# A change to a kernel

A Trainium2 kernel in raw Bass. Each change is traced through the code before it is run; then its result is given, and at the end why.

## The kernel

This version passes the check below. Parts that the changes do not touch are left out, as marked.

~~~python
import concourse.bass as bass
from concourse import mybir
from contextlib import ExitStack
P = 128
class Chain:
    def __init__(self, engine, semaphore):
        self.engine, self.semaphore, self.count, self.step = engine, semaphore, 0, None
    def __call__(self, instruction):
        self.mark(instruction)
        self.wait()
    def mark(self, instruction):
        instruction.then_inc(self.semaphore, 1)
        self.count += 1
    def wait(self, but=0):
# ... lines 15 to 20 left out
def gps_layer(nc, x, src, dst, gnn_w1, gnn_b1, gnn_w2, gnn_b2, gnn_a, wqkv, wout, bout,
              gamma, beta, wr, br, ffn_w1, ffn_b1, ffn_w2, ffn_b2, out):
    f32, i32, f16 = mybir.dt.float32, mybir.dt.int32, mybir.dt.float16
    u16, u32 = mybir.dt.uint16, mybir.dt.uint32
    ALU, ACT, AX = mybir.AluOpType, mybir.ActivationFunctionType, mybir.AxisListType
    DVE = mybir.EngineType.DVE
    ds = bass.ds
    N, F = x.shape
    E = src.shape[0]
    KT = F // P
    NB = -(-N // P)
    LAST = N - (NB - 1) * P
    COLS, REST = E // P, E % P
    U = 16
    EC = -(-(COLS + 1) // U) * U
    NC = -(-((E + NB * (P - 1)) // P) // U) * U
# ... lines 37 to 40 left out
    SW = 64
# ... lines 42 to 45 left out
    HALF = P // 2
    NH = (NB + 1) // 2
    IB = 4
    FC = F + 1
    RING = 16
# ... lines 51 to 58 left out
    OH = 8
    NO_CHUNK = 2048
    R7 = 7
    NR7 = NB // R7
    PART_OF = (0, 0, 0, 1, 1, 2, 2)
    PART = (3, 2, 2)
    HEADS, DH = 8, 64
    INNER = HEADS * DH
    PAIRS = INNER // P
    EPS = 1e-5
    NE, D, H = ffn_w1.shape
    HT = H // P
    G = 4
# ... lines 72 to 80 stand in the diff
    ctx = ExitStack()
    with ctx:
        def sb(name, shape, dt):
            return ctx.enter_context(nc.sbuf_tensor(name, shape, dt))
        def sem(name):
            return ctx.enter_context(nc.semaphore(name))
        def dram(name, shape, dt=f32):
            return nc.dram_tensor(name, shape, dt).ap()
        ctx.enter_context(nc.allow_non_contiguous_dma("the last column of edges"))
        PS = ctx.enter_context(nc.psum_tensor("PS", [P, 8, 512], f32))
        tables = [dram(f"table{p}", (NB * P, F)) for p in range(4)]
        blk_dram = [dram(f"blk_dram{o}", (P, NW), i32) for o in range(2)]
# ... lines 93 to 99 left out
        ye_d = dram("ye_d", (2 * NB * P + NCE * P, F))
        scattered_d = dram("scattered_d", (P * NC, 1), i32)
        skip_d = dram("skip_d", (NB * P, F))
        accs = [sb(f"acc{n}", [P, NB, FC], f32) for n in range(2)]
# ... lines 104 to 107 left out
        idx = [sb(f"idx{o}", [P, NC + U], i32) for o in range(2)]
        dl = [sb(f"dl{o}", [P, NC + U], f16) for o in range(2)]
        blk_row = [sb(f"blk_row{o}", [1, P * NW], i32) for o in range(2)]
        iota_c = sb("iota_c", [P, NC], f16)
        iota_f = sb("iota_f", [P, P], f32)
        iota_h = sb("iota_h", [P, P], f16)
        iota_1 = sb("iota_1", [P, P], f16)
# ... lines 115 to 119 left out
        z16 = sb("z16", [P, P], f16)
# ... lines 121 to 124 left out
        def carve(base, sizes):
            views, at = {}, 0
            for name, (shape, dt) in sizes.items():
                n = 1
                for s in shape:
                    n *= s
                words = -(-n * (2 if dt in (f16, u16) else 4) // 4)
                v = base[:, at:at + words]
                if dt is not f32:
                    v = v.bitcast(dt)
                if len(shape) == 2:
                    v = v.rearrange("p (a b) -> p a b", b=shape[1])
                if len(shape) == 3:
                    v = v.rearrange("p (a b c) -> p a b c", b=shape[1], c=shape[2])
                views[name] = v
                at += words
            assert at <= base.shape[1], (at, base.shape)
            return views
        acc_flat = [a[:, :, :].rearrange("p b f -> p (b f)") for a in accs]
        gbuf_flat = gbuf[:, :, :].rearrange("p b f -> p (b f)")
# ... lines 145 to 160 left out
        ohc, ohs = [ring0["ohc"], ring1["ohc"]], [ring0["ohs"], ring1["ohs"]]
        r.update(r1)
        edges, key16, pos, ti, row_of = (r[k] for k in ("edges", "key16", "pos", "ti", "row_of"))
# ... lines 164 to 167 left out
        ohv = r["ohv"].rearrange("p (k f) n -> p k f n", f=2)
        small = sb("small", [P, 8, SW], f32)
        nch, endc, first, mean_c, rstd_c, var_c, tmp_c = (small[:, k, :] for k in range(7))
        nega = small[:, 7, 0:1]
        stats7, mv7 = sb("stats7", [P, R7, 6], f32), sb("mv7", [P, R7, 2], f32)
        nch_i = sb("nch_i", [P, 2], i32)
        bw = sb("bw", [P, NW], f32)
        bw_i = sb("bw_i", [P, NW], i32)
        x_sb = acc_flat[1][:, 0:NB * F].rearrange("p (b f) -> p b f", f=F)
        ln = carve(acc_flat[0], {
            "xn": ((R7, F), f32), "xt": ((R7, F), f32), "t1": ((R7, F), f32), "mv": ((NB, 2), f32),
            "w1": ((KT, F), f32), "wkv": ((KT * 2 * INNER,), f32), "woutT": ((PAIRS * F,), f32),
            "place": ((SC_FROM * U,), i32), "edge": ((SC_FROM * U,), i32),
            "mask": ((MR, EC), f16), "carry": ((EC,), f16), "behind": ((P,), f16), "spread": ((NB - 1 + P,), f16),
            "blocks_before": ((P,), f16), "blocks_upto": ((SW,), f16), "nch_b": ((P,), f16)})
        behind, spread, blocks_before, blocks_upto, nch_b = (
            ln[k] for k in ("behind", "spread", "blocks_before", "blocks_upto", "nch_b"))
        mx = carve(region, {
# ... lines 186 to 189 left out
        negative = [region[:, at:at + R7 * F].rearrange("p (b f) -> p b f", f=F)
                    for at in (0, KT * 2 * INNER + 2 * PAIRS * F)]
        raw = carve(gbuf_flat, {"wkv": ((2 * PAIRS, F), f32), "wout": ((KT, INNER), f32)})
        fr = carve(region, {"w1": ((NE, KT, H), f32), "b2r": ((NE, F), f32), "w2g": ((KT, F), f32),
                            "gb": ((2, KT), f32), "wr": ((KT, NE), f32), "br": ((NE,), f32),
                            "skip": ((G, F), f32), "resid": ((G, F), f32)})
        fa_ = carve(acc_flat[0], {"w2": ((NE, HT, F), f32), "b1r": ((NE, H), f32), "shift": ((KT, P), f32)})
        fg = carve(gbuf_flat, {"gT": ((KT, G * P), f32), "xh": ((2, G * F), f32), "xft": ((KT, G * P), f32)})
        fo = carve(ohg_flat, {"skip": ((G, F), f32), "resid": ((G, F), f32)})
        skips, resids = [fo["skip"], fr["skip"]], [fo["resid"], fr["resid"]]
        xh = [fg["xh"][:, n, :].rearrange("p (b f) -> p b f", f=F) for n in range(2)]
        NK = 2 * NB
        fs = sb("fs", [P, 800], f32)
# ... lines 203 to 217 stand in the diff
        s_pad, s_const, s_raw = sem("s_pad"), sem("s_const"), sem("s_raw")
        s_edges, s_x, s_w, s_vec = sem("s_edges"), sem("s_x"), sem("s_w"), sem("s_vec")
        s_dve, s_pool = sem("s_dve"), sem("s_pool")
        s_bw = [sem(f"s_bw{o}") for o in range(2)]
        s_mask, s_hist, s_nch, s_first, s_carry, s_rank, s_put = [
            sem(n) for n in ("s_mask", "s_hist", "s_nch", "s_first", "s_carry", "s_rank", "s_put")]
        s_bwd, s_bwr = [[sem(f"{n}{o}") for o in range(2)] for n in ("s_bwd", "s_bwr")]
        s_oh, s_ohs, s_sorted, s_idx = [[sem(f"{n}{o}") for o in range(2)] for n in ("s_oh", "s_ohs", "s_sorted", "s_idx")]
        s_used = sem("s_used")
        s_stat, s_sd, s_ln, s_xn, s_xtc, s_t1c, s_xpad = [
            sem(n) for n in ("s_stat", "s_sd", "s_ln", "s_xn", "s_xtc", "s_t1c", "s_xpad")]
        s_lnd = [sem(f"s_lnd{n}") for n in range(3)]
        s_g = [sem(f"s_g{k}") for k in range(U // IB)]
        s_ohg, s_mm, s_acc = [[sem(f"{n}_{p}") for p in range(4)] for n in ("s_ohg", "s_mm", "s_acc")]
        s_zero, s_fin, s_tab = sem("s_zero"), sem("s_fin"), sem("s_tab")
        s_empty, s_emptied, s_places, s_scattered = [sem(n) for n in ("s_empty", "s_emptied", "s_places", "s_scattered")]
        s_sc = [sem(f"s_sc{h}") for h in range(2)]
        s_hz, s_hr = sem("s_hz"), sem("s_hr")
        s_wkv, s_wkvc, s_xtl, s_kv, s_sq, s_var, s_sdv, s_kn, s_dots = [
            sem(n) for n in ("s_wkv", "s_wkvc", "s_xtl", "s_kv", "s_sq", "s_var", "s_sdv", "s_kn", "s_dots")]
        s_dz, s_dcp, s_pp, s_ppc, s_gm, s_gmc = [sem(n) for n in ("s_dz", "s_dcp", "s_pp", "s_ppc", "s_gm", "s_gmc")]
        s_sl, s_mix, s_res, s_st = [sem(n) for n in ("s_sl", "s_mix", "s_res", "s_st")]
# ... lines 240 to 250 stand in the diff
        sort_from = (SC_FROM, 0)
        N_CONST = 14
        XG0 = 4 * TURNS * IB * 16
        N_VEC = 4 * 16
        N_FW = 9 * 16
        def chunk_sum(p, k):
            j = k % banked(p)
            return PS[:, 4 + j, 0:FC] if p < 2 else PS[:, 4 + j // 2, (j % 2) * F:(j % 2 + 1) * F]
        def rows(d, b, n=1):
            return d[ds(b * P, n * P), :].rearrange("(b p) f -> p b f", p=P)
        def by_group(engine, first, second, third, link=None, links=0):
# ... lines 262 to 264 left out
            with engine.Fori(0, (NG - 2) // 2) as i:
# ... lines 266 to 279 left out
        def settle(engine):
            engine.sem_inc(s_settled, 1)
        block = ctx.enter_context(nc.Block())
        @block.sync
        def _(sp):
            sp.wait_ge(s_pad, 2)
            for n, e in enumerate((dst, src)):
# ... lines 287 to 292 left out
            for n, v in enumerate((gnn_b1, bout, gnn_b2)):
                sp.dma_start(vecs[:, n, :], v.unsqueeze(0).broadcast_to([P, F])).then_inc(s_vec, 16)
            sp.dma_start(a_col[:, :], gnn_a.unsqueeze(0).broadcast_to([P, 1])).then_inc(s_vec, 16)
# ... lines 296 to 322 left out
            def store_table(p):
                for n in range(NR7):
                    sp.wait_ge(s_fin, p * NR7 + n + 1)
                    sp.dma_start(rows(tables[p + 1], n * R7, R7), accs[p % 2][:, n * R7:(n + 1) * R7, 0:F]).then_inc(s_tab, 16)
# ... lines 327 to 333 left out
            with sp.Fori(0, NB) as i:
                sp.wait_ge(s_kv, i + 1)
                settle(sp)
                sp.dma_start(mx["xt"], xt_d[ds(i * P, P), :].rearrange("p (k n) -> p k n", k=KT)).then_inc(s_xtl, 16)
            store_table(1)
            sp.wait_ge(s_gm, 1)
            with sp.Fori(0, NB) as i:
                sp.dma_start(mx["xt"], xt_d[ds(i * P, P), :].rearrange("p (k n) -> p k n", k=KT)).then_inc(s_sl, 16)
                sp.dma_start(mx["xb"], xpad_d[ds(i * P, P), :]).then_inc(s_sl, 16)
                sp.dma_start(mx["xnb"], xn_d[ds(i * P, P), :]).then_inc(s_sl, 16)
                sp.wait_ge(s_res, i + 2)
                settle(sp)
                sp.dma_start(resid_d[ds(i * P, P), :], mx["rs"]).then_inc(s_st, 16)
                sp.dma_start(skip_d[ds(i * P, P), :], mx["sk"]).then_inc(s_st, 16)
# ... lines 348 to 352 left out
            sp.dma_start(fr["b2r"], ffn_b2.rearrange("(a e) f -> a e f", a=1).broadcast_to([P, NE, F])).then_inc(s_fw, 16)
            sp.dma_start(fr["wr"], wr.rearrange("(k p) e -> p k e", p=P)).then_inc(s_fw, 16)
            for n, v in enumerate((gamma, beta)):
                sp.dma_start(fr["gb"][:, n, :], v.rearrange("(k p) -> p k", p=P)).then_inc(s_fw, 16)
            sp.dma_start(fr["br"], br.unsqueeze(0).broadcast_to([P, NE])).then_inc(s_fw, 16)
            sp.wait_ge(s_tab, 48 * NR7)
            sp.dma_start(fa_["w2"], ffn_w2.rearrange("e (t p) f -> p e t f", p=P)).then_inc(s_fw, 16)
            sp.dma_start(fa_["b1r"], ffn_b1.rearrange("(a e) f -> a e f", a=1).broadcast_to([P, NE, H])).then_inc(s_fw, 16)
# ... lines 361 to 366 left out
            def store(q, par, n):
                sp.wait_ge(s_xf, q + 1)
                settle(sp)
                sp.dma_start(rows(xf_d, q * G, n), xh[par][:, 0:n, :]).then_inc(s_xfd, 16)
                sp.wait_ge(s_xfd, (q + 1) * 16)
                sp.sem_inc(s_xfree, 1)
            sp.sem_inc(s_xfree, 2)
            sp.wait_ge(s_fin, 3 * NR7 + 1)
            by_group(sp, load, lambda q, par, n: None, store)
            sp.sem_inc(s_yfreed, ER)
            with sp.Fori(0, NCE // ER) as i:
                for k in range(ER):
                    sp.wait_ge(s_ys[k], i * 16 + 16)
# ... lines 380 to 385 stand in the diff
                if q >= 2:
                    sp.wait_ge(s_add, q - 1)
                sp.dma_start(yl[q % 2][0:m, 0:n, :, :], ye_d[q * G * 2 * P:q * G * 2 * P + n * 2 * m, :].rearrange("(b p j) f -> p b j f", p=m, j=2)).then_inc(s_yl[q % 2], 16)
            sp.wait_ge(s_xpad, 16)
        @block.gpsimd
        def _(pool):
            link = Chain(pool, s_pool)
            gp = nc.gpsimd
            gp.memset(edges, NB * P).then_inc(s_pad, 1)
            gp.memset(x_sb[:, NB - 1, :], 0.0).then_inc(s_pad, 1)
            gp.memset(scattered, 0).then_inc(s_empty, 1)
            def iota(t, n, base, mult):
                return gp.iota(t, pattern=[[1, n]], base=base, channel_multiplier=mult, allow_small_or_imprecise_dtypes=True)
            iota(iota_f[:, :], P, 0, 0).then_inc(s_const, 1)
            iota(iota_h[:, :], P, 0, 0).then_inc(s_const, 1)
            iota(iota_1[:, :], P, 1, 0).then_inc(s_const, 1)
            iota(iota_c[:, :], NC, 0, 0).then_inc(s_const, 1)
            iota(iota_w[:, :], NW, 0, NW).then_inc(s_const, 1)
            gp.memset(ones[:, :], 1.0).then_inc(s_const, 1)
            gp.memset(z16[:, :], 0.0).then_inc(s_const, 1)
            link(gp.memset(lower[:, :], 1.0))
            link(gp.affine_select(out=lower[:, :], in_=lower[:, :], compare_op=ALU.is_gt, fill=0.0, base=0,
                                  pattern=[[1, P]], channel_multiplier=-1))
            link(gp.memset(ident[:, :], 0.0))
            gp.affine_select(out=ident[:, :], in_=ident[:, :], compare_op=ALU.not_equal, fill=1.0, base=0,
                             pattern=[[-1, P]], channel_multiplier=1).then_inc(s_const, 1)
            link(gp.memset(behind[:, :], -1.0))
            gp.affine_select(out=behind[:, :], in_=behind[:, :], compare_op=ALU.is_ge, fill=0.0, base=0,
                             pattern=[[-1, P]], channel_multiplier=1).then_inc(s_const, 1)
            link(gp.memset(spread[:, :], 0.0))
            link(gp.memset(spread[:, NB - 1:NB], 1.0))
            gp.memset(spread[:, NB - 1 + HALF:NB + HALF], 1.0).then_inc(s_const, 1)
            link(gp.memset(blocks_before[:, 0:HALF], 1.0))
            link(gp.memset(blocks_before[:, HALF:P], 0.0))
            gp.affine_select(out=blocks_before[:, 0:HALF], in_=blocks_before[:, 0:HALF], compare_op=ALU.is_gt, fill=0.0, base=0,
                             pattern=[[1, HALF]], channel_multiplier=-1).then_inc(s_const, 1)
            link(gp.memset(blocks_upto[:, :], 1.0))
            gp.affine_select(out=blocks_upto[:, :], in_=blocks_upto[:, :], compare_op=ALU.is_ge, fill=0.0, base=0,
                             pattern=[[1, SW]], channel_multiplier=-1).then_inc(s_const, 1)
            link(gp.memset(row_of[:, :, :], 0.0))
            link(gp.affine_select(out=row_of[:, :, :], in_=row_of[:, :, :], compare_op=ALU.not_equal, fill=float(P), base=0,
                                  pattern=[[-1, NB], [0, P]], channel_multiplier=1))
            gp.affine_select(out=row_of[:, :, :], in_=row_of[:, :, :], compare_op=ALU.not_equal, fill=1.0, base=-HALF,
                             pattern=[[-1, NB], [0, P]], channel_multiplier=1).then_inc(s_const, 1)
# ... lines 430 to 435 left out
            gp.affine_select(out=sm["pad"], in_=sm["pad"], compare_op=ALU.is_gt, fill=float(NE), base=LAST,
                             pattern=[[0, 1]], channel_multiplier=-1).then_inc(s_const, 1)
            def memset_acc(p):
                gp.memset(accs[p % 2][:, :, :], 0.0).then_inc(s_zero, 1)
            def gather_pass(p):
                pool.wait_ge(s_idx[p % 2], 1)
                for c in range(NC):
                    pool.wait_ge(s_acc[p], c + 1)
                    gp.indirect_dma_start(gbuf[:, c % U, 0:F], None, tables[p],
                                          bass.IndirectOffsetOnAxis(idx[p % 2][:, c:c + 1], 0)).then_inc(s_g[c % U // IB], 16)
            def scatter(i, h):
                if i:
                    pool.wait_ge(s_sc[h], i * (U * 16))
                for c in range((2 * i + h) * U, (2 * i + h + 1) * U):
                    gp.indirect_dma_start(scattered_d, bass.IndirectOffsetOnAxis(ln["place"][:, c:c + 1], 0),
                                          ln["edge"][:, c:c + 1], None).then_inc(s_sc[h], 16)
            pool.wait_ge(s_wkvc, 2)
            gp.memset(gbuf[:, :, F:FC], 1.0).then_inc(s_zero, 1)
# ... lines 454 to 464 left out
            memset_acc(0)
            gather_pass(0)
            pool.wait_ge(s_idx[1], 1)
            memset_acc(1)
            pool.wait_ge(s_tab, 16 * NR7)
            gather_pass(1)
            memset_acc(2)
            pool.wait_ge(s_tab, 32 * NR7)
            gather_pass(2)
            memset_acc(3)
# ... lines 475 to 487 stand in the diff
            def gather(k, count):
                pool.wait_ge(s_it, count)
                settle(pool)
                gp.indirect_dma_start(fe["xg"][:, k, :], None, xf_d, bass.IndirectOffsetOnAxis(sm["tokb"][:, k:k + 1], 0)).then_inc(s_g[k], 16)
            pool.wait_ge(s_ready, 1)
            pool.wait_ge(s_xfree, 2 + NG + 1)
            for k in range(ER):
                gather(k, k + 1)
# ... lines 496 to 502 stand in the diff
        def _(act):
            A = nc.scalar.activation
            act.dma_start(raw["wkv"], wqkv[INNER:3 * INNER, :].rearrange("(q p) c -> p q c", p=P)).then_inc(s_raw, 16)
            act.dma_start(raw["wout"], wout.rearrange("(k p) h -> p k h", p=P)).then_inc(s_raw, 16)
            act.wait_ge(s_wkv, 1)
            A(ln["wkv"], PS[:, 0:4, :].rearrange("p a b -> p (a b)"), ACT.Copy).then_inc(s_wkvc, 1)
            A(ln["woutT"], PS[:, 4:6, :].rearrange("p a b -> p (a b)"), ACT.Copy).then_inc(s_wkvc, 1)
            act.wait_ge(s_stat, 1)
            act.activation(tmp_c[:, 0:NB], var_c[:, 0:NB], ACT.Sqrt).then_inc(s_sd, 1)
            act.wait_ge(s_ln, 1)
            def normalized(b):
# ... lines 514 to 516 left out
                A(ln["xn"][:, b % R7, :], x_sb[:, b, :], ACT.Identity,
                  bias=mean_c[:, b:b + 1], scale=rstd_c[:, b:b + 1]).then_inc(s_xn, 1)
            normalized(0)
            for b in range(NB + 2):
# ... lines 521 to 523 left out
                if b >= 2:
                    A(ln["t1"][:, (b - 2) % R7, :], PS[:, 6 + b % 2, 0:F], ACT.Copy).then_inc(s_t1c, 1)
                if b < NB:
                    A(ln["xt"][:, b % R7, :], PS[:, 4 + b % 2, 0:F], ACT.Copy).then_inc(s_xtc, 1)
            def sort_column(o, i, k):
                c = i * U + k
                act.wait_ge(s_oh[o], (i - sort_from[o]) * U + (k + 1))
                A(ohv[:, k % RING, 0, :], ohs[o][:, k % RING, :], ACT.Copy, scale=field_a[o][:, ds(c, 1)])
                A(ohv[:, k % RING, 1, :], ohs[o][:, k % RING, :], ACT.Copy, scale=field_b[o][:, ds(c, 1)]).then_inc(s_ohs[o], 1)
# ... lines 533 to 547 left out
            def with_kv(i, k):
                if k == 7:
                    act.wait_ge(s_kv, i + 2)
                    A(mx["sq"].rearrange("p h d -> p (h d)"), PS[:, 0:2, :].rearrange("p a b -> p (a b)"), ACT.Square).then_inc(s_sq, 1)
                if k == 10:
                    act.wait_ge(s_var, i + 1)
                    A(mx["ss"][:, 1, :], mx["ss"][:, 0, :], ACT.Sqrt).then_inc(s_sdv, 1)
            turns(0, NB, with_kv)
            for n in range(NR7):
# ... lines 557 to 561 left out
                A(a, a, ACT.Relu).then_inc(s_hr, 1)
# ... lines 563 to 570 left out
            A(mx["pp"].rearrange("p a b -> p (a b)"), PS[:, 0:2, :].rearrange("p a b -> p (a b)"), ACT.Copy).then_inc(s_ppc, 1)
            act.wait_ge(s_gm, 1)
            A(gmat[:, :, :].rearrange("p a b -> p (a b)"), PS[:, 3, :], ACT.Copy, scale=1.0 / N).then_inc(s_gmc, 1)
# ... lines 574 to 582 left out
            turns(FOLD, FOLD + NE, fold_gamma)
            def act_first(q, par, n):
                act.wait_ge(s_gt, q + 1)
                A(fg["gT"][:, :, 0:n * P], PS[:, 0:2, 0:n * P], ACT.Copy).then_inc(s_gtc, 1)
            def act_second(q, par, n):
# ... lines 588 to 591 left out
                A(low, accs[1][:, ds(q * G, n), 0:F], ACT.Relu, scale=-1.0).then_inc(s_d1, 1)
                act.wait_ge(s_v1, q * 2 + 1)
                A(sm["rstd"][:, 1, 0:n], sm["rstd"][:, 0, 0:n], ACT.Sqrt).then_inc(s_d1, 1)
                act.wait_ge(s_v1, q * 2 + 2)
                settle(act)
                for j in range(n):
                    m = A(low[:, j, :], accs[1][:, ds(q * G + j, 1), 0:F].rearrange("p a f -> p (a f)"), ACT.Identity,
                          bias=sm["rstd"][:, 4, j:j + 1], scale=sm["rstd"][:, 2, j:j + 1])
                m.then_inc(s_xf, 1)
            def act_third(q, par, n):
                act.wait_ge(s_xft, q + 1)
                A(fg["xft"][:, :, 0:n * P], PS[:, 6:8, 0:n * P], ACT.Copy).then_inc(s_xftc, 1)
            by_group(act, act_first, act_second, act_third)
            act.wait_ge(s_ed, 1)
            A(fb_["w"][:, 1, :], fb_["w"][:, 0, :], ACT.Exp).then_inc(s_ex, 1)
            def copy_x(k, count):
                act.wait_ge(s_t1e, count)
                A(xT[:, k % 2, :], PS[:, k % 2, 0:F], ACT.Copy).then_inc(s_c1, 1)
            def gelu(k, count):
                act.wait_ge(s_b1, count)
                A(fe["h"][:, k % 2, :], fe["h"][:, k % 2, :], ACT.Gelu).then_inc(s_ge, 1)
            act.wait_ge(s_ready, 1)
            copy_x(0, 1)
            gelu(0, 1)
            copy_x(1, 2)
            with act.Fori(0, NCE // ER) as i:
                for k in range(ER):
                    act.wait_ge(s_t2, i * ER + (k + 1))
# ... lines 620 to 627 stand in the diff
                    act.dma_start(rows(out, q * G, G), accs[1][:, q * G:(q + 1) * G, 0:F]).then_inc(s_od, 16)
                else:
                    act.dma_start(out[q * G * P:N, :], accs[1][0:LAST, q * G, 0:F]).then_inc(s_od, 16)
            act.wait_ge(s_od, 16 * (NG + 1))
        @block.vector
        def _(dve):
            link = Chain(dve, s_dve)
            V = nc.vector
            TS, TT, STT = V.tensor_scalar, V.tensor_tensor, V.scalar_tensor_tensor
            def newton(s, v, r, s2, steps=range(5)):
                for step in steps:
# ... lines 639 to 641 left out
                    if step == 1:
                        link.mark(TT(r, v, r, ALU.mult))
                    if step == 2:
                        link.mark(TT(s2, s, r, ALU.add))
                    if step == 3:
                        link.mark(TS(s2, s2, 0.5, None, ALU.mult))
                    if step == 4:
                        link.mark(V.reciprocal(r, s2))
            def keys(o):
                link(TS(ti[:, 0, :], edges[:, o, :], 7, None, ALU.logical_shift_right))
                link(V.tensor_copy(key16, ti[:, 0, :]))
            def block_mask(b):
                TS(ln["mask"][:, b % MR, :], key16, float(b), None, ALU.is_equal).then_inc(s_mask, 1)
# ... lines 655 to 659 left out
            def carries(o):
                dve.wait_ge(s_hist, (o + 1) * NH)
                link(V.tensor_tensor_scan(pos[:, 0:HE], PS[:, 0, 0:HE], iota_c[:, 0:HE], 0.0, ALU.add, ALU.bypass))
                link(V.tensor_tensor_scan(pos[:, HE:EC], PS[:, 1, 0:HE], iota_c[:, 0:HE], pos[:, HE - 1:HE], ALU.add, ALU.bypass))
# ... lines 664 to 667 left out
                TS(nch_b[:, :], ones[:, :], nch[:, 0:1], None, ALU.mult).then_inc(s_nch, 1)
# ... lines 669 to 674 left out
                TS(ln["carry"], ti[:, 1, :], first[:, 0:1], None, ALU.add).then_inc(s_carry, 1)
# ... lines 676 to 692 left out
            def chunk_numbers(o):
# ... lines 694 to 696 left out
                TS(bw_i[:, :], bw[:, :], float(NB - 1), None, ALU.min).then_inc(s_bw[o], 1)
# ... lines 698 to 719 left out
            STT(out=ln["edge"], in0=field_a[0][:, c], scalar=1024.0, in1=field_b[0][:, c], op0=ALU.mult, op1=ALU.add).then_inc(s_places, 1)
# ... lines 721 to 738 left out
            STT(out=mean_c[:, 0:NB], in0=ln["mv"][:, :, 0], scalar=-1.0, in1=rstd_c[:, 0:NB], op0=ALU.mult, op1=ALU.mult).then_inc(s_ln, 1)
            def sort_column(o, i, k):
# ... lines 741 to 744 left out
                TS(ohs[o][:, k % RING, :], iota_h[:, :], slot_of[o][:, ds(c, 1)], None, ALU.is_equal).then_inc(s_oh[o], 1)
            def unpack(o):
# ... lines 747 to 763 left out
                TT(idx[o][:, 0:NC], a, b, ALU.bitwise_or).then_inc(s_idx[o], 1)
# ... lines 765 to 781 left out
            def add_chunk(p, i, k, block_of):
# ... lines 783 to 786 left out
                TT(a, a, chunk_sum(p, k), ALU.add).then_inc(s_acc[p], 1)
            def one_hots(p, i, h):
                TT(ohg[:, 8 * h:8 * h + 8, :], iota_1[:, :].unsqueeze(1).broadcast_to([P, 8, P]),
                   dl[p % 2][:, ds(i * U + 8 * h, 8)].unsqueeze(2).broadcast_to([P, 8, P]), ALU.is_equal).then_inc(s_ohg[p], 1)
# ... lines 791 to 794 left out
            def acc_pass(p, start, end, body=None):
                if start == 0:
                    if p == 0:
                        one_hots(p, 0, 0)
                    else:
                        dve.wait_ge(s_ohg[p - 1], 2 * TURNS if p == 1 else NC // IB)
# ... lines 801 to 822 left out
            def finish_mean(p):
                inverse(p)
                for n in range(NR7):
                    a, v = scaled(p, n)
                    TT(a, a, v, ALU.mult).then_inc(s_fin, 1)
# ... lines 828 to 839 left out
            def kv_body(i, k):
                ss = [mx["ss"][:, n, :] for n in range(4)]
                if k == 8:
                    dve.wait_ge(s_sq, i + 1)
                    link(V.tensor_reduce(ss[0], mx["sq"], AX.X, ALU.add))
                    TS(ss[0], ss[0], 1.0 / DH, EPS, ALU.mult, ALU.add).then_inc(s_var, 1)
# ... lines 846 to 850 left out
                if k == 15:
                    link.wait()
                    TT(mx["kv"], PS[:, 0:2, :].rearrange("p a (h d) -> p (a h) d", d=DH),
                       ss[2].unsqueeze(2).broadcast_to([P, 2 * HEADS, DH]), ALU.mult).then_inc(s_kn, 1)
# ... lines 855 to 862 left out
            def leaky(n):
                dve.wait_ge(s_hr, n + 1)
                a = accs[1][:, n * R7:(n + 1) * R7, 0:F]
                STT(out=a, in0=negative[n % 2], scalar=nega, in1=a, op0=ALU.mult, op1=ALU.add).then_inc(s_fin, 1)
# ... lines 867 to 875 left out
            def res_body(i, k):
                if k == 8:
# ... lines 878 to 881 left out
                    TT(mx["sk"], mx["xnb"], vecs[:, 2, :], ALU.add).then_inc(s_res, 1)
# ... lines 883 to 887 left out
            def fold_beta(i, k):
                if k == 8:
                    dve.wait_ge(s_fold, i - FOLD + 2)
                    b = fa_["b1r"][:, ds(i - FOLD, 1), :].rearrange("p a h -> p (a h)")
                    TT(b, b, PS[:, 0, :], ALU.add).then_inc(s_shift, 1)
# ... lines 893 to 897 left out
            TS(sm["nega"], a_col[:, 0:1], -1.0, None, ALU.mult).then_inc(s_shift, 1)
            dve.wait_ge(s_fold, 1)
            TT(fr["br"], fr["br"], PS[:, 1, 0:NE], ALU.add).then_inc(s_shift, 1)
# ... lines 901 to 903 left out
            V.memset(z16[:, 0:1], 0.0).then_inc(s_fin, 1)
# ... lines 905 to 910 left out
            def dve_second(q, par, n):
                x2, low = blocks(q, n), xh[par][:, 0:n, :]
# ... lines 913 to 931 left out
                TS(rstd[:, 0, 0:n], mv[:, 0:n, 1], 1.0 + EPS, EPS * EPS, ALU.mult, ALU.add).then_inc(s_v1, 1)
# ... lines 933 to 936 left out
                STT(out=rstd[:, 4, 0:n], in0=mv[:, 0:n, 0], scalar=-1.0, in1=rstd[:, 2, 0:n], op0=ALU.mult, op1=ALU.mult).then_inc(s_v1, 1)
            def dve_third(q, par, n):
# ... lines 939 to 946 left out
                for j in range(n):
                    m = V.max_index(sm["topi"][:, j, :], sm["top"][:, j, :], sm["lg"][:, j, :])
                link(m)
                V.tensor_copy(sm["tv"][:, :, ds(q * G, n)], sm["top"][:, 0:n, 0:2].rearrange("p b j -> p j b"))
                V.tensor_copy(sm["key"][:, :, ds(q * G, n)], sm["topi"][:, 0:n, 0:2].rearrange("p b j -> p j b")).then_inc(s_lgc, 1)
            by_group(dve, dve_first, dve_second, dve_third, link, 2 * (4 + 5 + 3))
            dve.wait_ge(s_lgc, 1 + NG + 1)
            w, wt, key = fb_["w"], fb_["wt"], sm["key"].rearrange("p j b -> p (j b)")
            TT(w[:, 0, :], sm["tv"][:, 1, :], sm["tv"][:, 0, :], ALU.subtract).then_inc(s_ed, 1)
            V.memset(fb_["run"], 0.0).then_inc(s_ei, 1)
            for j in range(2):
                link(TT(sm["key"][:, j, NB - 1:NB], sm["key"][:, j, NB - 1:NB], sm["pad"], ALU.add))
            for e in range(NE):
                link(TS(fb_["oh"], key, float(e), 0.0, ALU.is_equal, ALU.add, accum_out=fb_["cnt"][:, e:e + 1]))
            V.memset(fb_["pos"], float(NO_CHUNK * P)).then_inc(s_ecnt, 1)
            dve.wait_ge(s_ex, 1)
            link(TS(w[:, 2, :], w[:, 1, :], 1.0, None, ALU.add))
            link(V.reciprocal(wt[:, 0, :], w[:, 2, :]))
            link(TT(wt[:, 1, :], wt[:, 0, :], w[:, 1, :], ALU.mult))
            dve.wait_ge(s_etot, 1)
            dve.wait_ge(s_ecnt, 1)
            nci, nch_e, end_e, base_e = fb_["nchi"], fb_["nch"], fb_["endc"], fb_["base"]
            link(TS(nci[:, 0, :], PS[:, 0, 64:64 + NE], float(P - 1), None, ALU.add))
# ... lines 970 to 972 left out
            link(TT(base_e, end_e, nch_e, ALU.subtract))
            link(TS(base_e, base_e, float(P), -1.0, ALU.mult, ALU.add))
            link(TT(base_e, base_e, PS[:, 0, 0:NE], ALU.add))
            for e in range(NE):
                link(TS(fb_["oh"], key, float(e), None, ALU.is_equal))
                link(V.tensor_tensor_scan(fb_["run"], fb_["oh"], fb_["oh"], base_e[:, e:e + 1], ALU.add, ALU.bypass))
                link(V.copy_predicated(fb_["pos"], fb_["oh"].bitcast(i32), fb_["run"]))
            t = fb_["ti"]
            link(V.tensor_copy(t[:, 0, :], fb_["pos"]))
            link(TS(t[:, 1, :], t[:, 0, :], 7, None, ALU.logical_shift_right))
            link(V.tensor_copy(fb_["chunk"], t[:, 1, :]))
# ... lines 984 to 1002 stand in the diff
            link(V.tensor_copy(sm["dest"], fd["a"]))
# ... lines 1004 to 1010 stand in the diff
            TS(sm["eid"], fd["ew"], float(NE - 1), None, ALU.min).then_inc(s_ready, 1)
            dve.wait_ge(s_ready, 1)
            def experts_of(i):
                return nc.values_load_multi_w_load_instructions(
                    sm["eid"][0:1, ds(i * ER, ER + 1)], engines=(DVE,), min_val=0, max_val=NE - 1,
                    skip_runtime_bounds_check_because="computed on the chip as a minimum with NE - 1")[1]
            def token_numbers(k, w):
                V.tensor_copy(sm["tokb"][:, k:k + 1], sm["tok"][:, ds(w, 1)]).then_inc(s_it, 1)
            def add_b1(k, count, e):
                dve.wait_ge(s_up, count)
                TT(fe["h"][:, k % 2, :], PS[:, 2 + k % 2, :], fa_["b1r"][:, ds(e, 1), :].rearrange("p a f -> p (a f)"), ALU.add).then_inc(s_b1, 1)
            for k in range(ER):
                token_numbers(k, k)
            e0 = nc.values_load_multi_w_load_instructions(
                sm["eid"][0:1, 0:1], engines=(DVE,), min_val=0, max_val=NE - 1,
                skip_runtime_bounds_check_because="computed on the chip as a minimum with NE - 1")[1][0]
            add_b1(0, 1, e0)
            with dve.Fori(0, NCE // ER) as i:
                es = experts_of(i)
                for k in range(ER):
                    w_ = i * ER + k
                    dve.wait_ge(s_t1e, w_ + 1)
                    token_numbers(k, w_ + ER)
                    add_b1(k + 1, w_ + 2, es[k + 1])
                    dve.wait_ge(s_yfreed, w_ + 1)
                    V.tensor_copy(sm["destb"][:, k:k + 1], sm["dest"][:, ds(w_, 1)])
                    dve.wait_ge(s_dn, w_ + 1)
                    TT(fe["y"][:, k, :], PS[:, 6 + k % 2, 0:F], fr["b2r"][:, ds(es[k], 1), :].rearrange("p a f -> p (a f)"), ALU.add).then_inc(s_b2, 1)
# ... lines 1039 to 1047 stand in the diff
            pe.wait_ge(s_const, N_CONST)
            def signal(semaphore):
                pe.drain().then_inc(semaphore, 1)
            def histogram(o):
                for b in range(NB):
                    pe.wait_ge(s_mask, 2 * o * NB + b + 1)
                    for h in range(2):
                        m = MM(PS[:, h, 0:HE], spread[:, NB - 1 - b:NB - 1 - b + P], ln["mask"][:, b % MR, h * HE:(h + 1) * HE],
                               start=b == 0, stop=b == NB - 1)
                    if b % 2 or b == NB - 1:
                        m.then_inc(s_hist, 1)
            def first_chunks(o):
                pe.wait_ge(s_nch, o + 1)
                MM(PS[:, 2, 0:NB], blocks_before[:, :], nch_b[:, 0:NB], start=True, stop=True)
                MM(PS[:, 3, 0:NB], nch_b[:, :], blocks_upto[:, 0:NB], start=True, stop=True)
                signal(s_first)
                pe.wait_ge(s_carry, o + 1)
            def rank(o, b):
# ... lines 1066 to 1068 left out
                for h in range(2):
                    bank = PS[:, 2 * (b % 2) + h, 0:HE]
                    MM(bank, behind[:, :], ln["mask"][:, b % MR, h * HE:(h + 1) * HE], start=True, stop=False)
                    m = MM(bank, row_of[:, b, :], ln["carry"][:, h * HE:(h + 1) * HE], start=False, stop=True)
# ... lines 1073 to 1079 left out
            for kt in range(KT):
                for q in range(2 * PAIRS):
                    MM(PS[:, kt * 2 + q // PAIRS, (q % PAIRS) * P:(q % PAIRS + 1) * P],
# ... lines 1083 to 1105 left out
            def open_sort(o):
# ... lines 1107 to 1109 left out
                if o == 0:
                    pe.sem_inc(s_used, RING // SG)
# ... lines 1112 to 1130 left out
            def product_pass(p, start, end, body=None, columns=False):
                if start == 0:
                    pe.sem_inc(s_acc[p], U)
                for i in range(start, end):
                    for k in range(U):
                        if p == 0 and k % 8 == 0:
                            pe.wait_ge(s_ohg[p], i * 2 + (k // 8 + 1))
                        if p and k % IB == 0:
                            pe.wait_ge(s_ohg[p], i * (U // IB) + (k // IB + 1))
                        if k % IB == 0:
                            pe.wait_ge(s_g[k // IB], (i + (p * TURNS + 1)) * (IB * 16))
# ... lines 1142 to 1176 left out
            pe.sem_inc(s_kv, 1)
# ... lines 1178 to 1203 left out
            pe.sem_inc(s_mix, 1)
            pe.sem_inc(s_res, 1)
# ... lines 1206 to 1222 left out
            pe.sem_inc(s_lgc, 1)
# ... lines 1224 to 1229 left out
            def turn_sums(q, n):
                transposed(0, lambda j: accs[1][:, q * G + j, 0:F], n).then_inc(s_gt, 1)
            def second_weights(q, par, n):
# ... lines 1233 to 1235 left out
                for j in range(n):
                    for kt in range(KT):
                        m = MM(PS[:, 2 + 2 * par + j // 2, (j % 2) * F:(j % 2 + 1) * F], fg["gT"][:, kt, j * P:(j + 1) * P],
# ... lines 1239 to 1244 left out
            def logits(q, n):
                pe.wait_ge(s_xftc, q + 1)
                for j in range(n):
                    for kt in range(KT):
                        m = MM(PS[:, 6, j * NE:(j + 1) * NE], fg["xft"][:, kt, j * P:(j + 1) * P],
# ... lines 1250 to 1257 left out
                second_weights(q + 1, (q + 1) % 2, G)
                logits(q - 1, G)
            turn_sums(NG, 1)
            turn_rows(NG - 2, 0, G)
            second_weights(NG, 0, 1)
            logits(NG - 2, G)
            turn_rows(NG - 1, 1, G)
            logits(NG - 1, G)
            turn_rows(NG, 0, 1)
            logits(NG, 1)
# ... lines 1268 to 1284 stand in the diff
                    skip_runtime_bounds_check_because="computed on the chip as a minimum with NE - 1")[1]
            def turn_x(k, count):
                pe.wait_ge(s_g[k % ER], XG0 + count)
                for kt in range(KT):
                    m = TR(PS[:, k % 2, kt * P:(kt + 1) * P], fe["xg"][:, k % ER, kt * P:(kt + 1) * P], ident[:, :])
                m.then_inc(s_t1e, 1)
            def up(k, count, e):
                pe.wait_ge(s_c1, count)
                for kt in range(KT):
                    m = MM(PS[:, 2 + k % 2, :], xT[:, k % 2, kt * P:(kt + 1) * P],
                           fr["w1"][:, ds(e, 1), kt, :].rearrange("p a f -> p (a f)"), start=kt == 0, stop=kt == KT - 1)
                m.then_inc(s_up, 1)
            pe.wait_ge(s_ready, 1)
            pe.sem_inc(s_b2, 2)
            e0 = load_experts(sm["eid"][0:1, 0:1])[0]
# ... lines 1300 to 1302 left out
            with pe.Fori(0, NCE // ER) as i:
                es = load_experts(sm["eid"][0:1, ds(i * ER, ER + 1)])
                for k in range(ER):
                    w = i * ER + k
                    pe.wait_ge(s_ge, w + 1)
                    for t in range(HT):
                        m = TR(PS[:, 4 + k % 2, t * P:(t + 1) * P], fe["h"][:, k % 2, t * P:(t + 1) * P], ident[:, :])
                    m.then_inc(s_t2, 1)
                    turn_x(k + 2, i * 16 + (16 if k + 2 < ER else 32))
                    up(k + 1, w + 2, es[k + 1])
                    pe.wait_ge(s_c2, w + 1)
                    pe.wait_ge(s_b2, w + 1)
                    for t in range(HT):
                        m = MM(PS[:, 6 + k % 2, 0:F], fe["hT"][:, k % 2, t * P:(t + 1) * P],
                               fa_["w2"][:, ds(es[k], 1), t, :].rearrange("p a f -> p (a f)"), start=t == 0, stop=t == HT - 1)
                    m.then_inc(s_dn, 1)
# ... lines 1319 to 1334 left out
~~~

## The check

Each version is built for the chip and then run in the instruction-level simulator with its race detector on. The run must end, and the outputs must be finite and agree with the reference within bounds. A version can fail by a data race, a semaphore race, a deadlock, NaN or inf, wrong values, a read of memory that it has not written, or a refusal by the build. The simulator fills memory that was never written with NaN and refuses most reads of bytes that still belong to an earlier tile.

## Change 1, to the kernel above

~~~diff
--- before.py
+++ after.py
@@ -72,9 +72,10 @@
     FOLD = 16
     ER = 4
     NCE = -(-((2 * N + NE * (P - 1)) // P) // ER) * ER
-    CE7 = 7
+    ES = 7
+    LOWEST = 1024
     NG = NB // G
-    assert U // IB == ER and OH % IB == 0
+    assert U // IB == ER and OH % IB == 0 and 2 * NB * P + LOWEST < 31744 and 2 * NB % ES == 0 and 2 * ES <= RING
     assert NB % R7 == 0 and NB == NG * G + 1 and NG % 2 == 0 and SORT_TURNS % 2 == 0 and HC <= 512
     assert NB < SORT_TURNS and NB < TURNS and SC_FROM * U <= COLS
     assert NB < HALF and HE <= 512 and NC <= 2048
@@ -203,15 +204,16 @@
         sm = carve(fs, {"inv": ((G,), f32), "stats": ((G, 6), f32), "mv": ((G, 2), f32), "rstd": ((5, G), f32), "nega": ((1,), f32),
                         "lg": ((G, NE), f32), "top": ((G, 8), f32), "topi": ((G, 8), u32),
                         "tv": ((2, NB), f32), "key": ((2, NB), f32), "pad": ((1,), f32),
-                        "tok": ((NCE + ER,), i32), "dest": ((NCE,), i32), "wgt": ((NCE,), f32),
+                        "tok": ((NCE + ER,), i32), "dest": ((NCE,), i32),
                         "eid": ((NCE + ER,), i32), "tokb": ((ER,), i32), "destb": ((ER,), i32)})
         fb_ = carve(ohg_flat, {"pos": ((NK,), f32), "run": ((NK,), f32), "oh": ((NK,), f32), "chunk": ((NK,), f32),
-                               "slot": ((NK,), f32), "ti": ((2, NK), i32), "val": ((NK,), f32), "w": ((4, NB), f32),
-                               "wt": ((2, NB), f32), "cnt": ((NE,), f32), "nch": ((NE,), f32), "nchi": ((2, NE), i32),
+                               "slot": ((NK,), f32), "ti": ((2, NK), i32), "code": ((NK,), i32), "w": ((4, NB), f32),
+                               "wt": ((2, NB), f32), "val": ((NK,), f32), "code16": ((NK,), u16), "cnt": ((NE,), f32), "nch": ((NE,), f32), "nchi": ((2, NE), i32),
                                "endc": ((NE,), f32), "base": ((NE,), f32)})
-        fc = carve(gbuf_flat, {"ohs": ((CE7, P), f32), "ohc": ((CE7, NCE), f32), "ohv": ((CE7, 2, NCE), f32)})
+        fc = carve(gbuf_flat, {"ohs": ((RING, P), f16), "ohv": ((RING, NCE), f16)})
         fd = carve(gbuf_flat, {"iw": ((NCE + ER,), f32), "ge": ((NCE + ER, NE), f32), "ew": ((NCE + ER,), f32),
-                               "dummy": ((NCE,), f32), "none": ((NCE,), f32), "a": ((NCE,), f32)})
+                               "dummy": ((NCE,), f32), "none": ((NCE,), f32), "a": ((NCE,), f32), "v": ((NCE,), f32),
+                               "v16": ((NCE,), f16), "vi": ((NCE,), i32)})
         fe = carve(gbuf_flat, {"xg": ((ER, F), f32), "h": ((2, H), f32), "hT": ((2, H), f32), "y": ((ER, F), f32)})
         xT = carve(ohg_flat, {"xT": ((2, F), f32)})["xT"]
         yl = [gbuf_flat[:, n * 2 * G * F:(n + 1) * 2 * G * F].rearrange("p (b j f) -> p b j f", b=G, j=2) for n in range(2)]
@@ -240,11 +242,11 @@
         s_wd, s_wl, s_settled = [sem(n) for n in ("s_wd", "s_wl", "s_settled")]
         s_fw = sem("s_fw")
         (s_gt, s_gtc, s_u, s_z, s_v1, s_d1, s_fold, s_shift, s_xf, s_xfd, s_xfree, s_xft, s_xftc, s_lg, s_lgc,
-         s_ei, s_ed, s_ex, s_ecnt, s_etot, s_eoh, s_eohv, s_eused, s_eopen, s_esort, s_iw, s_ready,
-         s_it, s_t1e, s_c1, s_up, s_b1, s_ge, s_t2, s_c2, s_dn, s_b2, s_scl, s_yfreed, s_add, s_od) = [sem(n) for n in (
+         s_ei, s_ed, s_ex, s_ecnt, s_etot, s_eoh, s_eused, s_esort, s_iw, s_ready,
+         s_it, s_t1e, s_c1, s_up, s_b1, s_ge, s_t2, s_c2, s_dn, s_b2, s_yfreed, s_add, s_od) = [sem(n) for n in (
              "s_gt s_gtc s_u s_z s_v1 s_d1 s_fold s_shift s_xf s_xfd s_xfree s_xft s_xftc s_lg s_lgc "
-             "s_ei s_ed s_ex s_ecnt s_etot s_eoh s_eohv s_eused s_eopen s_esort s_iw s_ready "
-             "s_it s_t1e s_c1 s_up s_b1 s_ge s_t2 s_c2 s_dn s_b2 s_scl s_yfreed s_add s_od").split()]
+             "s_ei s_ed s_ex s_ecnt s_etot s_eoh s_eused s_esort s_iw s_ready "
+             "s_it s_t1e s_c1 s_up s_b1 s_ge s_t2 s_c2 s_dn s_b2 s_yfreed s_add s_od").split()]
         s_fl = [sem(f"s_fl{n}") for n in range(2)]
         s_ys = [sem(f"s_ys{k}") for k in range(ER)]
         s_yl = [sem(f"s_yl{k}") for k in range(2)]
@@ -380,6 +382,7 @@
                     sp.sem_inc(s_yfreed, 1)
             for k in range(ER):
                 sp.wait_ge(s_g[k], XG0 + 16 * (NCE // ER + 1))
+            sp.wait_ge(s_ge, NCE + 1)
             for q in range(NG + 1):
                 n = G if q < NG else 1
                 m = P if q < NG else LAST
@@ -475,13 +478,7 @@
             pool.wait_ge(s_tab, 48 * NR7)
             gather_pass(3)
             pool.wait_ge(s_ei, 1)
-            gp.iota(fb_["val"], pattern=[[1, 2], [2 * P, NB]], base=1, channel_multiplier=2,
-                    allow_small_or_imprecise_dtypes=True).then_inc(s_ei, 1)
-            with pool.Fori(0, NK // CE7) as i:
-                pool.wait_ge(s_eoh, i + 1)
-                for f, v in enumerate((fb_["val"], fb_["wt"].rearrange("p j b -> p (j b)"))):
-                    if f == 0:
-                        gp.tensor_tensor(fc["ohv"][:, :, 0, :], fc["ohc"], v[:, ds(i * CE7, CE7)].unsqueeze(2).broadcast_to([P, CE7, NCE]), ALU.mult).then_inc(s_eohv, 1)
+            gp.iota(fb_["code"], pattern=[[1, 2], [2 * P, NB]], base=1 + LOWEST, channel_multiplier=2).then_inc(s_ei, 1)
             pool.wait_ge(s_esort, 1)
             gp.iota(fd["iw"], pattern=[[1, NCE + ER]], base=0, channel_multiplier=0, allow_small_or_imprecise_dtypes=True).then_inc(s_iw, 1)
             gp.iota(fd["dummy"], pattern=[[P, NCE]], base=2 * NB * P + 1, channel_multiplier=1, allow_small_or_imprecise_dtypes=True).then_inc(s_iw, 1)
@@ -496,7 +493,7 @@
             with pool.Fori(0, NCE // ER) as i:
                 for k in range(ER):
                     gather(k, i * ER + (ER + k + 1))
-                    pool.wait_ge(s_scl, i * ER + (k + 1))
+                    pool.wait_ge(s_b2, i * ER + (k + 3))
                     settle(pool)
                     gp.indirect_dma_start(ye_d, bass.IndirectOffsetOnAxis(sm["destb"][:, k:k + 1], 0), fe["y"][:, k, :], None).then_inc(s_ys[k], 16)
         @block.scalar
@@ -620,8 +617,6 @@
                     A(fe["hT"][:, k % 2, :], PS[:, 4 + k % 2, :], ACT.Copy).then_inc(s_c2, 1)
                     copy_x(k, i * ER + (k + 3))
                     gelu(k + 1, i * ER + (k + 2))
-                    act.wait_ge(s_b2, i * ER + (k + 3))
-                    A(fe["y"][:, k, :], fe["y"][:, k, :], ACT.Copy, scale=sm["wgt"][:, ds(i * ER + k, 1)]).then_inc(s_scl, 1)
             for q in range(NG + 1):
                 act.wait_ge(s_add, q + 1)
                 if q < NG:
@@ -984,19 +979,24 @@
             link(TS(t[:, 1, :], t[:, 0, :], P - 1, None, ALU.bitwise_and))
             link(V.tensor_copy(fb_["slot"], t[:, 1, :]))
             dve.wait_ge(s_ei, 2)
+            link(V.tensor_copy(fb_["code16"], fb_["code"]))
+            link(V.tensor_copy(fb_["val"], fb_["code16"].bitcast(f16)))
             dve.wait_ge(s_xfree, 2 + NG + 1)
-            with dve.Fori(0, NK // CE7) as i:
-                dve.wait_ge(s_eused, i + 1)
-                c = ds(i * CE7, CE7)
-                def wide(v, n):
-                    return v[:, c].unsqueeze(2).broadcast_to([P, CE7, n])
-                TT(fc["ohc"], iota_c[:, 0:NCE].unsqueeze(1).broadcast_to([P, CE7, NCE]), wide(fb_["chunk"], NCE), ALU.is_equal).then_inc(s_eoh, 1)
-                TT(fc["ohs"], iota_f[:, :].unsqueeze(1).broadcast_to([P, CE7, P]), wide(fb_["slot"], P), ALU.is_equal)
-                dve.wait_ge(s_eoh, i + 1)
-                TT(fc["ohv"][:, :, 1, :], fc["ohc"], wide(wt.rearrange("p j b -> p (j b)"), NCE), ALU.mult).then_inc(s_eopen, 1)
+            for c in range(NK):
+                if c >= 2 * ES and c % ES == 0:
+                    dve.wait_ge(s_eused, c // ES - 1)
+                at = c % (2 * ES)
+                TS(fc["ohs"][:, at, :], iota_h[:, :], fb_["slot"][:, c:c + 1], None, ALU.is_equal)
+                m = TS(fc["ohv"][:, at, :], iota_c[:, 0:NCE], fb_["chunk"][:, c:c + 1], fb_["val"][:, c:c + 1],
+                       ALU.is_equal, ALU.mult)
+                if c % ES == ES - 1:
+                    m.then_inc(s_eoh, 1)
             dve.wait_ge(s_esort, 1)
             dve.wait_ge(s_iw, 2)
-            v = PS[:, 0, 0:NCE]
+            v = fd["v"]
+            link(V.tensor_copy(fd["v16"], PS[:, 1, 0:NCE]))
+            link(V.tensor_copy(fd["vi"], fd["v16"].bitcast(u16)))
+            link(TS(v, fd["vi"], float(-LOWEST), 0.0, ALU.add, ALU.max))
             link(TS(fd["none"], v, 0.0, None, ALU.is_equal))
             link(V.memset(sm["tok"], 0))
             link(STT(out=fd["a"], in0=v, scalar=-1.0, in1=fd["none"], op0=ALU.add, op1=ALU.add))
@@ -1004,7 +1004,6 @@
             link(TS(sm["tok"][:, 0:NCE], sm["dest"], 1, None, ALU.logical_shift_right))
             link(TT(fd["dummy"], fd["dummy"], fd["none"], ALU.mult))
             link(STT(out=sm["dest"], in0=v, scalar=-1.0, in1=fd["dummy"], op0=ALU.add, op1=ALU.add))
-            link(V.tensor_copy(sm["wgt"], PS[:, 0, NCE:2 * NCE]))
             link(TT(fd["ge"], fd["iw"].unsqueeze(2).broadcast_to([P, NCE + ER, NE]),
                     end_e.unsqueeze(1).broadcast_to([P, NCE + ER, NE]), ALU.is_ge))
             link(V.tensor_reduce(fd["ew"], fd["ge"], AX.X, ALU.add))
@@ -1039,9 +1038,14 @@
             for q in range(NG + 1):
                 n, m = (G, P) if q < NG else (1, LAST)
                 dve.wait_ge(s_yl[q % 2], 16 * (q // 2 + 1))
-                x2 = accs[1][0:m, q * G:q * G + n, 0:F]
-                link(TT(x2, x2, yl[q % 2][0:m, 0:n, 0, :], ALU.add))
-                TT(x2, x2, yl[q % 2][0:m, 0:n, 1, :], ALU.add).then_inc(s_add, 1)
+                for j in range(2):
+                    for b in range(n):
+                        x2 = accs[1][0:m, q * G + b, 0:F]
+                        a = STT(out=x2, in0=yl[q % 2][0:m, b, j, :], scalar=wt[0:m, j, q * G + b:q * G + b + 1], in1=x2,
+                                op0=ALU.mult, op1=ALU.add)
+                    if j == 0:
+                        link(a)
+                a.then_inc(s_add, 1)
         @block.tensor
         def _(pe):
             MM, TR = nc.tensor.matmul, nc.tensor.transpose
@@ -1268,17 +1272,14 @@
             pe.wait_ge(s_ecnt, 1)
             MM(PS[:, 0, 0:NE], lower[:, :], fb_["cnt"], start=True, stop=True)
             MM(PS[:, 0, 64:64 + NE], ones[:, :], fb_["cnt"], start=True, stop=True).then_inc(s_etot, 1)
-            pe.sem_inc(s_eused, 1)
-            pe.wait_ge(s_eoh, 1)
-            MM(PS[:, 0, 0:2 * NCE], z16[:, :], iota_c[:, 0:2 * NCE], start=True, stop=False)
-            with pe.Fori(0, NK // CE7) as i:
-                pe.wait_ge(s_eopen, i + 1)
-                pe.wait_ge(s_eohv, i + 1)
-                for k in range(CE7):
-                    m = MM(PS[:, 0, 0:2 * NCE], fc["ohs"][:, k, :], fc["ohv"][:, k, :, :].rearrange("p f c -> p (f c)"),
-                           start=False, stop=False)
-                m.then_inc(s_eused, 1)
-            MM(PS[:, 0, 0:2 * NCE], z16[:, :], iota_c[:, 0:2 * NCE], start=False, stop=True).then_inc(s_esort, 1)
+            MM(PS[:, 1, 0:NCE], z16[:, :], iota_c[:, 0:NCE], start=True, stop=False)
+            for c in range(NK):
+                if c % ES == 0:
+                    pe.wait_ge(s_eoh, c // ES + 1)
+                m = MM(PS[:, 1, 0:NCE], fc["ohs"][:, c % (2 * ES), :], fc["ohv"][:, c % (2 * ES), :], start=False, stop=False)
+                if c % ES == ES - 1:
+                    m.then_inc(s_eused, 1)
+            MM(PS[:, 1, 0:NCE], z16[:, :], iota_c[:, 0:NCE], start=False, stop=True).then_inc(s_esort, 1)
             def load_experts(ap):
                 return nc.values_load_multi_w_load_instructions(
                     ap, engines=(mybir.EngineType.PE,), min_val=0, max_val=NE - 1,
~~~

### Trace

1. The diff in order.
 - Constants: CE7 becomes ES=7 and LOWEST=1024, with new asserts.
 - Carves: sm loses "wgt". fb_ gains "code" and "code16" and moves "val". fc becomes f16 "ohs"/"ohv". fd gains "v", "v16", "vi".
 - Semaphores s_eohv, s_eopen, s_scl go.
 - sync: a new wait on s_ge, NCE + 1.
 - gpsimd: an integer iota into "code"; the product loop goes; the scatter waits on s_b2.
 - scalar: the weighting of y goes.
 - vector: code to fp16, 98 unrolled columns, decode from PS bank 1, weighting in the last loop.
 - tensor: the token sort moves from bank 0 to bank 1, unrolled, width NCE.

2. Sizes. `NB == NG * G + 1`, NG even, NB % 7 == 0 and NB < 64 give NB=49, NG=12, NK=98. `PS[:, 4 + j // 2, (j % 2) * F` fits F=256, and H fills a bank, 512. New asserts: 2\*49\*128+1024 = 13568 < 31744; 98 % 7 = 0; 14 <= 16. All hold. NE is not printed; NE=8 gives NCE near 108.

3. Space in fb_. pos, run, oh, chunk, slot take words 0-489, ti to 686, code to 784, w to 980, wt to 1078, val to 1176, code16 (49 words) to 1225, then about 48 more. `fo` carves 2\*4\*256 = 2048 words from the same base, so it fits. fc takes 1024 + 864 words and fd about 1714 in gbuf, where yl takes 4096. Both fit.

4. Is the fp16 code exact? The iota gives 1025 + 2p + j + 256b, from 1025 (0x0401) to 13568 (0x3500). Each is a positive normal finite fp16 pattern. `code16` takes integer values below 65536, and `val` is its fp16 reading widened to fp32: exact. `TS(... ALU.is_equal, ALU.mult)` multiplies by 0 or 1 and rounds to f16 without loss. Its two pointer scalars, chunk and val, have the same dtype (fp32), as the Trainium skill's Vector scalar-operand section asks of two in one instruction.

5. Does the PSUM sum keep the pattern? Each (slot, chunk) meets at most one token, and all other addends are +0, since val, iota_c and z16 are nonnegative. The fp32 sum is the value itself. An empty place gives bits 0, then max(0-1024, 0) = 0; a filled one gives code-1024 = 1+2p+j+256b, what the old `v` held. A missing token has pos 2048\*128, chunk 2048, which matches no iota_c entry below NCE. A -0 would have decoded to 32768, but none can arise.

6. Ring by hand. Groups 0 and 1 use slots 0-6 and 7-13 with no wait. At c=14 DVE waits s_eused >= 1, met when PE ends group 0; c=49 waits >= 6, reusing group 5's slots; c=91 (group 13) waits >= 12, reusing group 11's. PE waits s_eoh >= 1..14, and DVE gives 14. The removed `pe.sem_inc(s_eused, 1)` matched the old numbering only. The increment sits on the last ohv write; the Vector queue is strict FIFO, so the group's earlier writes precede it. No cycle appears: DVE is at most two groups ahead.

7. Is bank 1 free when PE opens it? The old open waited on s_eoh because DVE read the counts in bank 0; bank 0 is now left alone until turn_x after s_ready. Bank 1 was read by ACT's `PS[:, 0:2, 0:n * P]` in act_first(NG). That precedes act_third(NG) on ACT, whose s_xftc `logits` awaits, and PE also awaits s_ecnt. The second zero matmul and the 98 others use start=False in a bank opened with start=True, so the written bits serve one group. DVE reads bank 1 after s_esort, on the stopping matmul, and s_ready holds turn_x back from that bank.

8. gbuf overlaps. fc is first written after s_lgc and `s_xfree, 2 + NG + 1`, which cover PE and the xh stores. Pool writes fd iw and dummy only after s_esort, when PE has read fc. DVE writes v16, vi and v after s_esort, each step linked. h and xg follow s_ready, by which time fd is read out.

9. Scatter on s_b2. PE adds 2 after s_ready; DVE adds one per y, and only after s_dn from PE, so the two sources are ordered. y(w) brings s_b2 to w+3; pool waits i\*4+k+3: w=0 at 3, w=5 at 8, last at NCE+2. Right value. destb is copied before the same increment on DVE. y[k] is overwritten only after s_yfreed, fed by s_ys.

10. Did ACT's removed s_b2 wait guard anything else? hT(w+1) overwrites what down(w-1) read, and s_t2 at w+2 follows it on PE, whose matmuls complete in program order. xT(w+2) awaits turn_x(w+2), issued after up(w). h(w+1) is written after s_up w+2, which follows the transposes of w-1. Down(w) still awaits s_b2 >= w+1 for its bank. Banks 0-5 keep s_c1, s_ge and s_c2. Nothing opens.

11. Does yl land on a live gelu? The last gelu works on h in gbuf, and the old s_scl chain covered it. Now `sp.wait_ge(s_ge, NCE + 1)`: one gelu before the loop plus NCE inside makes NCE+1 exactly, so it is reachable and complete. PE's last reads of gbuf precede the last s_dn, hence s_b2, hence s_ys.

12. Does wt survive to the end? It sits at words 980-1077; xT covers 0-511 of the same base. No printed later writer reaches it. `wt[0:m, j, q * G + b:...]` is [m,1] fp32. For q=12: n=1, m=LAST, column 48. j=0 writes are linked before j=1 reads them, and link waits on the last of an in-order queue. s_add is raised once per q, on the j=1 instruction. Weighting after the load is the same product; dummy rows are never loaded.

13. Operands: iota to int32, f16 matmuls on both sides, PSUM read by Vector only, in-place STT at identical addresses. The name tuple and string of semaphores match.

14. Weighing. No fault was found. The riskiest new access is the yl load over h, closed by `sp.wait_ge(s_ge, NCE + 1)`; next is bank 1's opening, closed by s_xftc and s_ecnt. A pass is the forecast; what remains is in unprinted lines and bitcast details.

Verdict before the run: it passes the check (chance of passing: 89 in 100).

### Result

The version passed the check. It also gave the right result on a Trainium2 chip.

## Why change 1 passed

A near version failed with a data race:

~~~text
PsumBankConflict: PSUM bank conflict (core 0): DVE READ(PS) and the earlier PE WRITE(PS) both use PSUM bank 0, partitions 0-31, and nothing orders them: the earlier instruction is PE instruction #10389 and engine DVE is only synchronized with PE instructions through #10388.
Prior Instruction I-81840 :  PE Matmult out=[dt.float32@PS_set:[[4096, 128], [1, 108]]] in=[dt.float16@iota_c_set:[[880, 128], [1, 108]], dt.float16@z16_set:[[128, 128], [1, 128]]] start_tensor_calc=True stop_tensor_calc=False tile_size=(128, 128) tile_position=(0, 0) 
[cut]
~~~

From that version to this one:

~~~diff
--- before.py
+++ after.py
@@ -383,4 +383,5 @@
             for k in range(ER):
                 sp.wait_ge(s_g[k], XG0 + 16 * (NCE // ER + 1))
+            sp.wait_ge(s_ge, NCE + 1)
             for q in range(NG + 1):
                 n = G if q < NG else 1
@@ -994,5 +995,5 @@
             dve.wait_ge(s_iw, 2)
             v = fd["v"]
-            link(V.tensor_copy(fd["v16"], PS[:, 0, 0:NCE]))
+            link(V.tensor_copy(fd["v16"], PS[:, 1, 0:NCE]))
             link(V.tensor_copy(fd["vi"], fd["v16"].bitcast(u16)))
             link(TS(v, fd["vi"], float(-LOWEST), 0.0, ALU.add, ALU.max))
@@ -1272,12 +1273,12 @@
             MM(PS[:, 0, 0:NE], lower[:, :], fb_["cnt"], start=True, stop=True)
             MM(PS[:, 0, 64:64 + NE], ones[:, :], fb_["cnt"], start=True, stop=True).then_inc(s_etot, 1)
-            MM(PS[:, 0, 0:NCE], z16[:, :], iota_c[:, 0:NCE], start=True, stop=False)
+            MM(PS[:, 1, 0:NCE], z16[:, :], iota_c[:, 0:NCE], start=True, stop=False)
             for c in range(NK):
                 if c % ES == 0:
                     pe.wait_ge(s_eoh, c // ES + 1)
-                m = MM(PS[:, 0, 0:NCE], fc["ohs"][:, c % (2 * ES), :], fc["ohv"][:, c % (2 * ES), :], start=False, stop=False)
+                m = MM(PS[:, 1, 0:NCE], fc["ohs"][:, c % (2 * ES), :], fc["ohv"][:, c % (2 * ES), :], start=False, stop=False)
                 if c % ES == ES - 1:
                     m.then_inc(s_eused, 1)
-            MM(PS[:, 0, 0:NCE], z16[:, :], iota_c[:, 0:NCE], start=False, stop=True).then_inc(s_esort, 1)
+            MM(PS[:, 1, 0:NCE], z16[:, :], iota_c[:, 0:NCE], start=False, stop=True).then_inc(s_esort, 1)
             def load_experts(ap):
                 return nc.values_load_multi_w_load_instructions(
~~~

The weakest place is the opening matmul of the token sort. DVE reads the counts with `PS[:, 0, 64:64 + NE]` and `PS[:, 0, 0:NE]` after `dve.wait_ge(s_etot, 1)`. The original kernel opened its sort in the same bank, but behind `pe.wait_ge(s_eoh, 1)`, which DVE could meet only after those reads. The change drops that wait ahead of the opening.

The near version still opened in bank 0. Its message names PE #10389, fp16 `z16` times `iota_c`, 108 columns, with DVE synchronized only through #10388. That is likely the totals matmul carrying `s_etot`; which of the two count reads collided is not named, likely the first. Columns 0 to 107 also cover both sets of counts, so overwritten counts are likely too (not run).

Here `MM(PS[:, 1, 0:NCE], ...)` and `tensor_copy(fd["v16"], PS[:, 1, 0:NCE])` leave bank 0 alone until `turn_x`, held by `pe.wait_ge(s_ready, 1)`. The deciding rule, in the message and in the Trainium skill's PSUM page, is that two engines touching one bank and quadrant must be ordered.

`sp.wait_ge(s_ge, NCE + 1)` orders the last gelu before the `yl` loads. The near run's message does not concern that pair, so what happens without the line is not run.

The trace in hindsight. The forecast was right. Step 7 decided it: it named the DVE count reads as the reason for the old wait and saw bank 0 left alone. Step 14 ranked this place second, after the `yl` load.

Step 10 ends "Nothing opens". In fact dropping ACT's scaling and `s_scl` unorders the last gelu from the `yl` loads; step 11 finds this and closes it with the count 1 + NCE = 109.

Step 7's order of `act_first` before `act_third` rests on left-out lines of `by_group`. Step 2's NE=8 was a guess; the message confirms NCE as 108. The passes settle the bitcasts and the left-out order for this build and input.

To carry over. When a change drops a wait ahead of a matmul that opens an accumulation, list the other engines' pending reads of that PSUM bank, other columns included, and find what still orders each one or whether the bank has changed.
